# A change to a kernel

A Trainium2 kernel in raw Bass. Each change is traced through the code before it is run; then its result is given, and at the end why.

## The inputs

The reference program's inputs, by name, type and shape:

~~~text
dense_ctx: float32 [2048, 16]
ids: int32 [2048, 39]
tbl_0: float32 [12500, 16]
tbl_1: float32 [1250, 16]
tbl_2: float32 [1250, 16]
tbl_3: float32 [125000, 16]
tbl_4: float32 [1000, 16]
tbl_5: float32 [125000, 16]
tbl_6: float32 [12500, 16]
tbl_7: float32 [1250, 16]
tbl_8: float32 [1250, 16]
tbl_9: float32 [12500, 16]
tbl_10: float32 [12500, 16]
tbl_11: float32 [12500, 16]
tbl_12: float32 [1000, 16]
tbl_13: float32 [1000, 16]
tbl_14: float32 [1000, 16]
tbl_15: float32 [1250, 16]
tbl_16: float32 [125000, 16]
tbl_17: float32 [1250, 16]
tbl_18: float32 [1000, 16]
tbl_19: float32 [1250, 16]
tbl_20: float32 [1250, 16]
tbl_21: float32 [1250, 16]
tbl_22: float32 [12500, 16]
tbl_23: float32 [125000, 16]
tbl_24: float32 [12500, 16]
tbl_25: float32 [1000, 16]
tbl_26: float32 [1000, 16]
tbl_27: float32 [125000, 16]
tbl_28: float32 [12500, 16]
tbl_29: float32 [12500, 16]
tbl_30: float32 [1250, 16]
tbl_31: float32 [1250, 16]
tbl_32: float32 [125000, 16]
tbl_33: float32 [1000, 16]
tbl_34: float32 [125000, 16]
tbl_35: float32 [1000, 16]
tbl_36: float32 [12500, 16]
tbl_37: float32 [125000, 16]
tbl_38: float32 [1000, 16]
W_top1: float32 [208, 512]
b_top1: float32 [512]
W_top2: float32 [512, 256]
b_top2: float32 [256]
W_top3: float32 [256, 1]
L0_rec_W0: float32 [128, 1521]
L0_rec_b0: float32 [128]
L0_rec_W1: float32 [128, 2496]
L0_rec_b1: float32 [128]
~~~

## The kernel

This version passes the check below.

~~~python
import concourse.bass as bass
from concourse import mybir
from contextlib import ExitStack
B, F, D = 2048, 39, 16
H1, L0, L1 = 64, 128, 128
DENSE, N1, N2 = 16, 512, 256
BT = 128
NBT = B // BT
TD = 4
COLS = TD * BT
TPB = D // TD
TILES = NBT * TPB
GROUPS, PER_GROUP, PARTS = 4, 10, 3
EXTRA = 128 - 3 * F
C0 = 6
C1 = (F + 1) // 2
STEPS = [(0, 0), (1, 0), (0, 1), (1, 1), (0, 2)] + [(1, i) for i in range(2, C1 // 2)]
LAST_STEPS = [step for step in STEPS if step[0] == 1]
POOLED = {(1, 2), (1, 5), (1, 8)}
LAG = 5
SUB_LAG = 2
NREP = 3
NZ, NZH, NZP = 4, 8, 3
NLEFT = 2
P_T, P_A = 2, 8
P_E, P_Y1, P_Y0, P_AE, P_SE = P_T - 1, LAG - 1, LAG + 4, P_A - 1, 9
MLP_AT = [(2, 2), (2, 7), (3, 4)]
MLP_OUT_AT = [(q, p - 1) for q, p in MLP_AT]
SUM_FIRST_AT = [(2, 7), (2, 8)]
SUM_REST_AT = [(0, 7), (0, 8), (0, 10), (0, 11), (1, 0), (1, 1), (1, 2), (1, 3)]
LOOKUP_AT = [0, 1, 2, 3, 4, 5, 7, 8, 10, 11]
SPLIT_AT = [0, 1, 4]
P_SQ = 12
ROUND_AT = [3, 6]
def layer0_pairs():
    out = {h: [(h + s) % F for s in range(1, (F + 1) // 2)] for h in range(F)}
    chosen = [k * F // EXTRA for k in range(EXTRA)]
    gained = {s: 0 for s in chosen}
    for h in range(F):
        if h not in gained:
            s = min((x for x in out[h] if x in gained), key=lambda x: gained[x])
            out[h].remove(s)
            out[s].append(h)
            gained[s] += 1
    slots = 3 * C0
    chosen.sort(key=lambda s: -len(out[s]))
    left = [p % F for p in range(3 * F)] + chosen
    chunks = []
    for c in range(C0):
        rows = [out[p % F][3 * c + p // F] for p in range(3 * F)]
        rows += [out[s][slots + c] for s in chosen if slots + c < len(out[s])]
        chunks.append(rows)
    assert len({frozenset((left[p], m)) for rows in chunks for p, m in enumerate(rows)}) == F * (F - 1) // 2
    return left, chunks
def schedule():
    steps = [(0, 0, i) for i in range(C0 // 2)]
    for t in range(TILES):
        here = LAST_STEPS if t == TILES - 1 else STEPS
        steps += [(t + 1 - layer, layer, i) for layer, i in here]
    return steps
def banks():
    users = [(what, t) for t in range(2) for what in ("parts", "left")] + [("step", n) for n in range(C0 // 2)]
    n = C0 // 2
    for t in range(TILES):
        for p in range(len(LAST_STEPS if t == TILES - 1 else STEPS)):
            users.append(("step", n))
            n += 1
            if t + 2 < TILES and p == P_T:
                users.append(("parts", t + 2))
            if t + 2 < TILES and p == P_A:
                users.append(("left", t + 2))
            if t >= TPB and (t % TPB, p) in MLP_AT:
                users.append((f"mlp {MLP_AT.index((t % TPB, p))}", t // TPB - 1))
    return users + [(f"mlp {k}", NBT - 1) for k in range(3)]
def dlrm_cin_program(nc, dense_t, ids, tables, w0_a, w0_b, b0, w1, b1, wt1, bt1, wt2, bt2, wt3,
                     sel_pairs, sel_left, sel_layer1, row_mask, identity, out):
    f32, f32r, bf16, i32 = mybir.dt.float32, mybir.dt.float32r, mybir.dt.bfloat16, mybir.dt.int32
    ALU, ACT = mybir.AluOpType, mybir.ActivationFunctionType
    left, chunks0 = layer0_pairs()
    rows0 = [len(rows) for rows in chunks0]
    order = schedule()
    number = {s: n for n, s in enumerate(order)}
    split_steps = [n for n, (_, layer, i) in enumerate(order) if layer == 1]
    plain_steps = [n for n, (_, layer, i) in enumerate(order) if layer == 0]
    split_rank = {n: k for k, n in enumerate(split_steps)}
    plain_rank = {n: k for k, n in enumerate(plain_steps)}
    STEPS_B = TPB * len(STEPS)
    SPLITS_B = TPB * (C1 // 2)
    users = banks()
    turn = {user: k for k, user in enumerate(users)}
    assert (STEPS_B + 2 * TPB + 3) % NREP == 0
    POOLED_B = TPB * len(POOLED)
    def pooled(n):
        return order[n][1:] in POOLED and order[n][0] > 0
    low_rank = {n: sum(pooled(m) == pooled(n) for m in split_steps[:k])
                for k, n in enumerate(split_steps)}
    assert SPLITS_B % NZ == 0 and SPLITS_B % NZH == 0 and (STEPS_B - SPLITS_B) % NZP == 0 and STEPS_B % 2 == 0
    def count(bt, value, per):
        if isinstance(bt, int):
            return value
        assert value > 0
        return bt * per + (value - per)
    def wait(eng, sem, value):
        if not isinstance(value, int) or value > 0:
            eng.wait_ge(sem, value)
    ctx = ExitStack()
    with ctx:
        def sb(name, shape, dt):
            return ctx.enter_context(nc.sbuf_tensor(name, shape, dt))
        def sem(name):
            return ctx.enter_context(nc.semaphore(name))
        ident = sb("ident", [128, 128], bf16)
        sel0 = sb("sel0", [128, C0, 128], bf16)
        sela = sb("sela", [128, 128], bf16)
        sel1 = sb("sel1", [128, C1, 128], bf16)
        w0s = sb("w0s", [128, C0 + 1, L0], f32)
        wsqh = sb("wsqh", [128, L0], f32r)
        wsql = sb("wsql", [128, L0], f32r)
        w1h = sb("w1h", [128, C1, L1], f32r)
        w1l = sb("w1l", [128, C1, L1], f32r)
        wsq_both = sb("wsq_both", [128, L0], f32r)
        wsq_high = sb("wsq_high", [128, L0], f32r)
        wlast_both = sb("wlast_both", [128, L1], f32r)
        wlast_high = sb("wlast_high", [128, L1], f32r)
        wtmp = sb("wtmp", [128, 2, 128], f32)
        rowmask = sb("rowmask", [128, 4], f32)
        bias0 = sb("bias0", [128, 1], f32)
        bias1 = sb("bias1", [128, 1], f32)
        top1a = sb("top1a", [128, N1], f32)
        top1b = sb("top1b", [128, N1], f32)
        biast1 = sb("biast1", [128, N1 // 128], f32)
        top2 = sb("top2", [128, N1 // 128, N2], f32)
        biast2 = sb("biast2", [128, N2 // 128], f32)
        top3 = sb("top3", [128, N2 // 128], f32)
        idx = [sb(f"idx{k}", [128, F], i32) for k in range(2)]
        rows = [sb(f"rows{k}", [128, GROUPS * PER_GROUP, D], f32) for k in range(2)]
        one = sb("one", [128, 1], f32)
        settled = sb("settled", [1, 1], f32)
        rest1 = sb("rest1", [128, TD, GROUPS, PER_GROUP], f32)
        rest2 = sb("rest2", [128, TD, GROUPS, PER_GROUP], f32)
        parts = sb("parts", [128, TPB, TD, 128], bf16)
        ep = sb("ep", [128, TPB, COLS], bf16)
        left_e = sb("left_e", [128, NLEFT, COLS], f32)
        sq = sb("sq", [128, NLEFT, COLS], f32)
        sqh = sb("sqh", [128, NLEFT, COLS], f32r)
        sql = sb("sql", [128, NLEFT, COLS], f32r)
        y2 = sb("y2", [128, TPB, COLS], f32)
        relu0 = sb("relu0", [128, TPB, COLS], f32)
        relu1 = sb("relu1", [128, TPB, COLS], f32)
        z = sb("z", [128, NZ, 2, COLS], f32)
        zh = sb("zh", [128, NZH, 2, COLS], f32r)
        zl = sb("zl", [128, NZH, 2, COLS], f32r)
        zp = sb("zp", [128, NZP, 2, COLS], f32)
        stage = z[:, :, :, :].rearrange("p s c n -> p (s c n)")
        w1s = stage[:, 0:C1 * L1].rearrange("p (c o) -> p c o", o=L1)
        w0q = stage[:, C1 * L1:(C1 + C0) * L1].rearrange("p (c o) -> p c o", o=L0)
        suma = [sb(f"suma{k}", [128, COLS], f32) for k in range(2)]
        sumb = [sb(f"sumb{k}", [128, COLS], f32) for k in range(2)]
        feat_a = sb("feat_a", [128, BT], f32)
        feat_b = sb("feat_b", [128, BT], f32)
        hid1 = sb("hid1", [128, N1 // 128, BT], f32)
        hid2 = sb("hid2", [128, N2 // 128, BT], f32)
        score = sb("score", [1, BT], f32)
        ps = ctx.enter_context(nc.psum_tensor("ps", [128, 8, 512], f32))
        acc0, acc1 = ps[:, 2 * NREP, :], ps[:, 2 * NREP + 1, :]
        def slot(user):
            k = turn[user] % NREP
            return ps[:, 2 * k:2 * k + 2, :]
        consts_in = sem("consts_in")
        w_in = sem("w_in")
        mlp_in = sem("mlp_in")
        dense_in = sem("dense_in")
        idx_in = [sem(f"idx_in{k}") for k in range(2)]
        gathered = [sem(f"gathered{k}") for k in range(2)]
        zeroed = sem("zeroed")
        folded = sem("folded")
        w_high = sem("w_high")
        w_low = sem("w_low")
        w_ready = sem("w_ready")
        pool_did = sem("pool_did")
        rest_made = sem("rest_made")
        part2_made = sem("part2_made")
        parts_made = sem("parts_made")
        tr_done = sem("tr_done")
        ep_made = sem("ep_made")
        lrep_done = sem("lrep_done")
        left_made = sem("left_made")
        sq_made = sem("sq_made")
        sql_made = sem("sql_made")
        rep_done = sem("rep_done")
        z_made = sem("z_made")
        zh_made = sem("zh_made")
        zl_made = sem("zl_made")
        zl_pool = sem("zl_pool")
        w_done = sem("w_done")
        y2_half = sem("y2_half")
        acc0_read = sem("acc0_read")
        y2_made = sem("y2_made")
        acc1_read = sem("acc1_read")
        relu_read = [sem(f"relu_read{k}") for k in range(2)]
        feat_made = sem("feat_made")
        h1_done = sem("h1_done")
        h1_made = sem("h1_made")
        h2_done = sem("h2_done")
        h2_made = sem("h2_made")
        s_done = sem("s_done")
        s_made = sem("s_made")
        stored = sem("stored")
        out_row = out.rearrange("n o -> o n")
        block = ctx.enter_context(nc.Block())
        CONSTS, WEIGHTS, MLPS = 7, 3, 7
        def read_of(bt, user):
            what, n = user
            made, per = {"step": (z_made, STEPS_B), "parts": (ep_made, TPB), "left": (left_made, TPB),
                         "mlp 0": (h1_made, 1), "mlp 1": (h2_made, 1), "mlp 2": (s_made, 1)}[what]
            return made, count(bt, n + 1, per)
        def low_done(n):
            return (zl_pool, POOLED_B) if pooled(n) else (zl_made, SPLITS_B - POOLED_B)
        @block.sync
        def _(sp):
            for k in range(2):
                sp.dma_start(idx[k][:, :], ids[k * BT:(k + 1) * BT, :]).then_inc(idx_in[k], 16)
            for tile, src in ((ident[:, :], identity), (sel0[:, :, :], sel_pairs), (sela[:, :], sel_left),
                              (sel1[:, :, :], sel_layer1), (rowmask[:, :], row_mask), (bias0[:, :], b0), (bias1[:, :], b1)):
                sp.dma_start(tile, src).then_inc(consts_in, 16)
            for tile, src in ((w0s[:, :, :], w0_a), (w0q[:, :, :], w0_b), (w1s[:, :, :], w1)):
                sp.dma_start(tile, src).then_inc(w_in, 16)
            sp.wait_ge(zeroed, 1)
            sp.dma_start(relu0[0:DENSE, 0, 0:BT], dense_t[:, 0:BT]).then_inc(dense_in, 16)
            for tile, src in ((top1a[:, :], wt1[H1:H1 + L1, :]), (top1b[H1:128, :], wt1[0:H1, :]),
                              (top1b[0:DENSE, :], wt1[H1 + L1:, :]), (biast1[:, :], bt1), (top2[:, :, :], wt2.rearrange("(k p) n -> p k n", p=128)),
                              (biast2[:, :], bt2), (top3[:, :], wt3)):
                sp.dma_start(tile, src).then_inc(mlp_in, 16)
            with sp.Fori(1, NBT // 2) as pair:
                for k in range(2):
                    sp.wait_ge(gathered[k], pair * (16 * F))
                    sp.dma_start(idx[k][:, :], ids[bass.ds((pair * 2 + k) * BT, BT), :]).then_inc(idx_in[k], 16)
            sp.wait_ge(stored, 16 * NBT)
        @block.gpsimd
        def _(pool):
            links = [0]
            per_pair = [0]
            def link(ins):
                links[0] += 1
                ins.then_inc(pool_did, 1)
            def linked(pair):
                if isinstance(pair, int):
                    wait(pool, pool_did, links[0])
                else:
                    pool.wait_ge(pool_did, pair * per_pair[0] + (links[0] - per_pair[0]))
            def settle(pair):
                linked(pair)
                link(nc.gpsimd.tensor_tensor(settled[:, :], one[0:1, :], one[0:1, :], ALU.add))
            def rounded(to, of):
                return nc.gpsimd.tensor_tensor(to, of, one[:, :].unsqueeze(2).unsqueeze(3).to_broadcast(
                    [128, TD, GROUPS, PER_GROUP]), ALU.mult)
            def lookup(k, f):
                pool.indirect_dma_start(rows[k][:, f, :], None, tables[f],
                                        bass.IndirectOffsetOnAxis(ap=idx[k][:, f:f + 1], axis=0))\
                    .then_inc(gathered[k], 16)
            def split(pair, k, q, part, tiles):
                src = rows[k][:, :, q * TD:(q + 1) * TD].rearrange("p (g j) d -> p d g j", g=GROUPS)
                to = [parts[:, q, :, :].rearrange("p d (g r) -> p d g r", g=GROUPS)
                      [:, :, :, n * PER_GROUP:(n + 1) * PER_GROUP] for n in range(PARTS)]
                if part == 0:
                    link(rounded(to[0], src))
                if part == 1:
                    linked(pair)
                    nc.gpsimd.tensor_tensor(rest1[:, :, :, :], src, to[0], ALU.subtract).then_inc(rest_made, 1)
                if part == 2:
                    pool.wait_ge(part2_made, tiles)
                    nc.gpsimd.tensor_tensor(rest2[:, :, :, :], rest1[:, :, :, :], to[1], ALU.subtract)\
                        .then_inc(rest_made, 1)
            relus = [relu0, relu1]
            feats = [feat_b, feat_a]
            def sum_first(l):
                nc.gpsimd.tensor_tensor(suma[l][:, :], relus[l][:, 0, :], relus[l][:, 1, :], ALU.add)\
                    .then_inc(relu_read[l], 1)
            def sum_rest(pair, bt, part):
                l = part % 2
                if part == 0:
                    wait(pool, feat_made, bt * 2)
                if part < 2:
                    nc.gpsimd.tensor_tensor(sumb[l][:, :], relus[l][:, 2, :], relus[l][:, 3, :], ALU.add)\
                        .then_inc(relu_read[l], 1)
                elif part < 4:
                    pool.wait_ge(relu_read[l], bt * 2 + 2)
                    link(nc.gpsimd.tensor_tensor(suma[l][:, :], suma[l][:, :], sumb[l][:, :], ALU.add))
                elif part < 6:
                    linked(pair)
                    link(nc.gpsimd.tensor_tensor(sumb[l][:, 0:2 * BT], suma[l][:, 0:2 * BT],
                                                 suma[l][:, 2 * BT:4 * BT], ALU.add))
                else:
                    linked(pair)
                    nc.gpsimd.tensor_tensor(feats[l][:, :], sumb[l][:, 0:BT], sumb[l][:, BT:2 * BT],
                                            ALU.add).then_inc(feat_made, 1)
            def low_part(n, c):
                if pooled(n):
                    r = split_rank[n]
                    pool.wait_ge(zh_made, c(r + 1, SPLITS_B))
                    if r >= NZH:
                        pool.wait_ge(w_done, c(split_steps[r - NZH] + 1, STEPS_B))
                    nc.gpsimd.tensor_tensor(zl[:, r % NZH, :, :], z[:, r % NZ, :, :],
                                            zh[:, r % NZH, :, :].bitcast(f32), ALU.subtract)\
                        .then_inc(zl_pool, 1)
            def iteration(pair, k, q):
                whole = isinstance(pair, int)
                bt = pair * 2 + k
                bt0 = bt if whole else 2 + k
                t0 = TPB * bt0 + q
                def c(value, per_btile):
                    assert whole or value > 0
                    return value if whole else pair * (2 * per_btile) + (value - 2 * per_btile)
                here = LAST_STEPS if t0 == TILES - 1 else STEPS
                n0 = number[(t0 + 1 - here[0][0], *here[0])]
                for p in range(len(here)):
                    low_part(n0 + p - SUB_LAG, c)
                    f = len(LOOKUP_AT) * q + (LOOKUP_AT.index(p) if p in LOOKUP_AT else F)
                    if f < F and (not whole or bt + 2 < NBT):
                        if f == 0:
                            pool.wait_ge(idx_in[k], c(16 * (bt0 // 2 + 2), 8))
                            pool.wait_ge(parts_made, c(TPB * (bt0 + 1), TPB))
                            settle(pair)
                        lookup(k, f)
                    if p in SPLIT_AT and (not whole or t0 + TPB < TILES):
                        if p == SPLIT_AT[0]:
                            if q == 0:
                                pool.wait_ge(gathered[1 - k], c(16 * F * ((bt0 + 1) // 2 + 1), 8 * F))
                            pool.wait_ge(tr_done, c(t0 + 1, TPB))
                            pool.wait_ge(parts_made, c(t0 + TPB, TPB))
                        split(pair, 1 - k, q, SPLIT_AT.index(p), c(t0 + TPB + 1, TPB))
                    if (q, p) in SUM_REST_AT and bt0 > 0:
                        part = SUM_REST_AT.index((q, p))
                        if part == 0:
                            pool.wait_ge(acc1_read, c(t0, TPB))
                            pool.wait_ge(acc0_read, c(t0, TPB))
                        sum_rest(pair, bt - 1, part)
                    if (q, p) in SUM_FIRST_AT:
                        l = SUM_FIRST_AT.index((q, p))
                        if l == 0:
                            pool.wait_ge(acc1_read, c(t0, TPB))
                            pool.wait_ge(acc0_read, c(t0, TPB))
                            pool.wait_ge(dense_in, c(16 * (bt0 + 1), 16))
                            if bt0 > 0:
                                linked(pair)
                        sum_first(l)
            def both(pair):
                for k in range(2):
                    for q in range(TPB):
                        iteration(pair, k, q)
            nc.gpsimd.memset(one[:, :], 1.0)
            nc.gpsimd.memset(parts[:, :, :, :], 0.0)
            for k in range(2):
                nc.gpsimd.memset(rows[k][:, F:, :], 0.0)
            nc.gpsimd.memset(top1b[:, :], 0.0)
            nc.gpsimd.memset(relu0[:, :, :], 0.0).then_inc(zeroed, 1)
            pool.wait_ge(zeroed, 1)
            pool.wait_ge(idx_in[0], 16)
            for f in range(F):
                lookup(0, f)
            pool.wait_ge(gathered[0], 16 * F)
            for q in range(TPB):
                for part in range(3):
                    if part == 0 and q:
                        pool.wait_ge(parts_made, q)
                    split(0, 0, q, part, q + 1)
            pool.wait_ge(idx_in[1], 16)
            for f in range(F):
                lookup(1, f)
            both(0)
            per_pair[0] = 2 * (TPB + 4 + 1)
            with pool.Fori(1, NBT // 2 - 1) as pair:
                both(pair)
            links[0] += per_pair[0] * (NBT // 2 - 3)
            both(NBT // 2 - 1)
            for n in range(len(order) - SUB_LAG, len(order)):
                low_part(n, lambda value, per_btile: value)
            pool.wait_ge(acc1_read, TILES)
            pool.wait_ge(acc0_read, TILES)
            for part in range(8):
                sum_rest(NBT // 2 - 1, NBT - 1, part)
        def iterations(eng, body):
            for q in range(TPB):
                body(0, q)
            with eng.Fori(1, NBT - 1) as bt:
                for q in range(TPB):
                    body(bt, q)
            for q in range(TPB):
                body(NBT - 1, q)
        @block.tensor
        def _(pe):
            def take_slot(bt, user):
                if turn[user] >= NREP:
                    made, value = read_of(bt, users[turn[user] - NREP])
                    pe.wait_ge(made, value)
                return slot(user)
            def transpose_parts(bt, t):
                tr = take_slot(bt, ("parts", t))
                pe.wait_ge(parts_made, count(bt, t + 1, TPB))
                for d in range(TD):
                    last = nc.tensor.matmul(tr[:, 0, d * BT:(d + 1) * BT], parts[:, t % TPB, d, :], ident[:, :],
                                            start=True, stop=True)
                last.then_inc(tr_done, 1)
            def replicate_left(bt, t):
                lrep = take_slot(bt, ("left", t))
                pe.wait_ge(ep_made, count(bt, t + 1, TPB))
                nc.tensor.matmul(lrep[:, 0, :], sela[:, :], ep[:, t % TPB, :], start=True, stop=True)\
                    .then_inc(lrep_done, 1)
            def replicate(bt, n):
                t, layer, i = order[n]
                rep = take_slot(bt, ("step", n))
                for c in range(2):
                    last = nc.tensor.matmul(rep[:, c, :], (sel1 if layer else sel0)[:, 2 * i + c, :],
                                            ep[:, t % TPB, :], start=True, stop=True)
                last.then_inc(rep_done, 1)
            def products(bt, n):
                t, layer, i = order[n]
                acc = acc1 if layer else acc0
                first, final = i == 0, i == (C1 if layer else C0) // 2 - 1
                if first:
                    wait(pe, acc1_read if layer else acc0_read, count(bt, t, TPB) if t else 0)
                if first and not layer:
                    pe.wait_ge(sql_made, count(bt, t + 1, TPB))
                    nc.tensor.matmul(acc, wsq_both[:, :], sqh[:, t % NLEFT, :], start=True, stop=False)
                    nc.tensor.matmul(acc, wsq_high[:, :], sql[:, t % NLEFT, :], start=False, stop=False)
                if n in split_rank:
                    made, per = low_done(n)
                    pe.wait_ge(made, count(bt, low_rank[n] + 1, per))
                else:
                    pe.wait_ge(z_made, count(bt, n + 1, STEPS_B))
                for c in range(2):
                    chunk = 2 * i + c
                    k = 128 if layer else rows0[chunk]
                    start, stop = first and layer == 1 and c == 0, final and c == 1
                    if n not in split_rank:
                        last = nc.tensor.matmul(acc, w0s[0:k, chunk, :], zp[0:k, plain_rank[n] % NZP, c, :],
                                                start=start, stop=stop)
                        continue
                    s = split_rank[n] % NZH
                    high, low = w1h[:, chunk, :], w1l[:, chunk, :]
                    if chunk == C1 - 1:
                        nc.tensor.matmul(acc, wlast_high[:, :], zl[:, s, c, :], start=False, stop=False)
                        last = nc.tensor.matmul(acc, wlast_both[:, :], zh[:, s, c, :], start=False, stop=stop)
                        continue
                    nc.tensor.matmul(acc, low, zh[:, s, c, :], start=start, stop=False)
                    nc.tensor.matmul(acc, high, zl[:, s, c, :], start=False, stop=False)
                    last = nc.tensor.matmul(acc, high, zh[:, s, c, :], start=False, stop=stop)
                last.then_inc(w_done, 1)
            def iteration(bt, q):
                t = TPB * (bt if isinstance(bt, int) else 1) + q
                here = LAST_STEPS if t == TILES - 1 else STEPS
                n0 = number[(t + 1 - here[0][0], *here[0])]
                for p in range(len(here)):
                    replicate(bt, n0 + p)
                    if n0 + p >= LAG + C0 // 2:
                        products(bt, n0 + p - LAG)
                    if p == P_T and t + 2 < TILES:
                        transpose_parts(bt, t + 2)
                    if p == P_A and t + 2 < TILES:
                        replicate_left(bt, t + 2)
                    if (q, p) in MLP_AT and t >= TPB:
                        mlp_layer(bt, MLP_AT.index((q, p)))
            def mlp_layer(bt, layer):
                b0 = bt if isinstance(bt, int) else 1
                mlp = take_slot(bt, (f"mlp {layer}", b0 - 1))[:, 0, :]
                if layer == 0:
                    pe.wait_ge(mlp_in, 16 * MLPS)
                    pe.wait_ge(feat_made, count(bt, 2 * b0, 2))
                    for m in range(N1 // 128):
                        ms = slice(m * 128, (m + 1) * 128)
                        nc.tensor.matmul(mlp[:, ms], top1b[:, ms], feat_b[:, :], start=True, stop=False)
                        last = nc.tensor.matmul(mlp[:, ms], top1a[:, ms], feat_a[:, :], start=False, stop=True)
                    last.then_inc(h1_done, 1)
                if layer == 1:
                    pe.wait_ge(h1_made, count(bt, b0, 1))
                    for m in range(N2 // 128):
                        ms = slice(m * 128, (m + 1) * 128)
                        for k in range(N1 // 128):
                            last = nc.tensor.matmul(mlp[:, ms], top2[:, k, ms], hid1[:, k, :],
                                                    start=k == 0, stop=k == N1 // 128 - 1)
                    last.then_inc(h2_done, 1)
                if layer == 2:
                    pe.wait_ge(h2_made, count(bt, b0, 1))
                    for k in range(N2 // 128):
                        last = nc.tensor.matmul(mlp[0:1, 0:BT], top3[:, k:k + 1], hid2[:, k, :],
                                                start=k == 0, stop=k == N2 // 128 - 1)
                    last.then_inc(s_done, 1)
            pe.wait_ge(consts_in, 16 * CONSTS)
            for t in range(2):
                transpose_parts(0, t)
                replicate_left(0, t)
            pe.wait_ge(w_ready, 1)
            for n in range(C0 // 2):
                replicate(0, n)
            for n in range(C0 // 2):
                products(0, n)
            iterations(pe, iteration)
            for n in range(len(order) - LAG, len(order)):
                products(0, n)
            for layer in range(3):
                mlp_layer(NBT, layer)
        @block.scalar
        def _(act):
            def high_part(bt, n):
                k = split_rank[n]
                act.wait_ge(z_made, count(bt, n + 1, STEPS_B))
                if k >= NZH:
                    act.wait_ge(w_done, count(bt, split_steps[k - NZH] + 1, STEPS_B))
                nc.scalar.activation(zh[:, k % NZH, :, :], z[:, k % NZ, :, :], ACT.Copy).then_inc(zh_made, 1)
            def parts_out(bt, t):
                act.wait_ge(tr_done, count(bt, t + 1, TPB))
                if t >= TPB:
                    act.wait_ge(rep_done, count(bt, number[(t - TPB, 1, C1 // 2 - 1)] + 1, STEPS_B))
                nc.scalar.activation(ep[:, t % TPB, :], slot(("parts", t))[:, 0, :], ACT.Copy)\
                    .then_inc(ep_made, 1)
            def left_out(bt, t):
                act.wait_ge(lrep_done, count(bt, t + 1, TPB))
                if t >= NLEFT:
                    act.wait_ge(w_done, count(bt, number[(t - NLEFT, 0, C0 // 2 - 1)] + 1, STEPS_B))
                nc.scalar.activation(left_e[:, t % NLEFT, :], slot(("left", t))[:, 0, :], ACT.Copy)\
                    .then_inc(left_made, 1)
            def squares_out(bt, t):
                act.wait_ge(left_made, count(bt, t + 1, TPB))
                if t >= NLEFT:
                    act.wait_ge(sql_made, count(bt, t - NLEFT + 1, TPB))
                nc.scalar.activation(sq[:, t % NLEFT, :], left_e[:, t % NLEFT, :], ACT.Square)
                nc.scalar.activation(sqh[:, t % NLEFT, :], left_e[:, t % NLEFT, :], ACT.Square)\
                    .then_inc(sq_made, 1)
            def round_rest(bt, t, part):
                act.wait_ge(rest_made, count(bt, 2 * t + part, 2 * TPB))
                to = parts[:, t % TPB, :, :].rearrange("p d (g r) -> p d g r", g=GROUPS)
                nc.scalar.activation(to[:, :, :, part * PER_GROUP:(part + 1) * PER_GROUP],
                                     (rest1 if part == 1 else rest2)[:, :, :, :], ACT.Copy)\
                    .then_inc(part2_made if part == 1 else parts_made, 1)
            def layer0_out(bt, t):
                act.wait_ge(w_done, count(bt, number[(t, 0, C0 // 2 - 1)] + 1, STEPS_B))
                if t >= TPB:
                    act.wait_ge(z_made, count(bt, number[(t - TPB, 1, C1 // 2 - 1)] + 1, STEPS_B))
                    act.wait_ge(relu_read[0], count(bt, (t - TPB) // 2 + 1, 2))
                s = t % TPB
                if s == 0 and t:
                    cols = bass.ds((bt + 1) * BT, BT)
                    act.dma_start(relu0[0:DENSE, 0, 0:BT], dense_t[:, cols]).then_inc(dense_in, 16)
                nc.scalar.activation(y2[0:H1, s, :], acc0[0:H1, :], ACT.Relu, bias=bias0[0:H1, :])\
                    .then_inc(y2_half, 1)
                nc.scalar.activation(relu0[H1:128, s, :], acc0[H1:128, :], ACT.Relu, bias=bias0[H1:128, :])\
                    .then_inc(acc0_read, 1)
                act.wait_ge(y2_half, count(bt, t + 1, TPB))
                nc.scalar.activation(y2[H1:128, s, :], y2[0:H1, s, :], ACT.Copy).then_inc(y2_made, 1)
            def layer1_out(bt, t):
                act.wait_ge(w_done, count(bt, number[(t, 1, C1 // 2 - 1)] + 1, STEPS_B))
                if t >= TPB:
                    act.wait_ge(relu_read[1], count(bt, (t - TPB) // 2 + 1, 2))
                nc.scalar.activation(relu1[:, t % TPB, :], acc1, ACT.Relu, bias=bias1[:, :])\
                    .then_inc(acc1_read, 1)
            def iteration(bt, q):
                t = TPB * (bt if isinstance(bt, int) else 1) + q
                here = LAST_STEPS if t == TILES - 1 else STEPS
                n0 = number[(t + 1 - here[0][0], *here[0])]
                for p, step in enumerate(here):
                    if step[0] == 1:
                        high_part(bt, n0 + p)
                    if p == P_E and t + 2 < TILES:
                        parts_out(bt, t + 2)
                    if p == P_Y1 and t > 0:
                        layer1_out(bt, t - 1)
                    if p == P_Y0 and t + 1 < TILES:
                        layer0_out(bt, t + 1)
                    if p == P_AE and t + 2 < TILES:
                        left_out(bt, t + 2)
                    if p == P_SE and t + 2 < TILES:
                        squares_out(bt, t + 2)
                    if p in ROUND_AT and t + TPB < TILES:
                        round_rest(bt, t + TPB, 1 + ROUND_AT.index(p))
                    if (q, p) in MLP_OUT_AT and t >= TPB:
                        mlp_out(bt, MLP_OUT_AT.index((q, p)))
            def mlp_out(bt, layer):
                b0 = bt if isinstance(bt, int) else 1
                mlp = slot((f"mlp {layer}", b0 - 1))[:, 0, :]
                done, made, hid, bias, n = [(h1_done, h1_made, hid1, biast1, N1 // 128),
                                            (h2_done, h2_made, hid2, biast2, N2 // 128),
                                            (s_done, s_made, None, None, 0)][layer]
                act.wait_ge(done, count(bt, b0, 1))
                for m in range(n):
                    last = nc.scalar.activation(hid[:, m, :], mlp[:, m * 128:(m + 1) * 128], ACT.Relu,
                                                bias=bias[:, m:m + 1])
                if layer == 2:
                    if b0 > 1 or b0 is not bt:
                        wait(act, stored, count(bt, 16 * (b0 - 1), 16) if b0 is bt else bt * 16 - 16)
                    last = nc.scalar.activation(score[:, :], mlp[0:1, 0:BT], ACT.Copy)
                last.then_inc(made, 1)
                if layer == 2:
                    act.wait_ge(s_made, count(bt, b0, 1))
                    act.dma_start(out_row[:, bass.ds((bt - 1) * BT, BT)], score[:, :]).then_inc(stored, 16)
            act.wait_ge(mlp_in, 16 * MLPS)
            act.wait_ge(folded, 1)
            nc.scalar.activation(wsqh[:, :], w0s[:, C0, :], ACT.Copy)
            nc.scalar.activation(w1h[:, :, :], w1s[:, :, :], ACT.Copy).then_inc(w_high, 1)
            act.wait_ge(consts_in, 16 * CONSTS)
            for t in range(TPB):
                for part in (1, 2):
                    round_rest(0, t, part)
            for t in range(2):
                parts_out(0, t)
                left_out(0, t)
                squares_out(0, t)
            layer0_out(0, 0)
            iterations(act, iteration)
            layer1_out(NBT - 1, TILES - 1)
            for layer in range(3):
                mlp_out(NBT, layer)
        @block.vector
        def _(dve):
            def pair_products(bt, n):
                t, layer, i = order[n]
                dve.wait_ge(rep_done, count(bt, n + 1, STEPS_B))
                if i == 0:
                    dve.wait_ge(y2_made if layer else left_made, count(bt, t + 1, TPB))
                if n in split_rank:
                    k = split_rank[n]
                    if k >= NZ:
                        low, per = low_done(split_steps[k - NZ])
                        dve.wait_ge(low, count(bt, low_rank[split_steps[k - NZ]] + 1, per))
                    to = z[:, k % NZ, :, :]
                else:
                    k = plain_rank[n]
                    if k >= NZP:
                        dve.wait_ge(w_done, count(bt, plain_steps[k - NZP] + 1, STEPS_B))
                    to = zp[:, k % NZP, :, :]
                factor = (y2[:, t % TPB, :] if layer else left_e[:, t % NLEFT, :]).unsqueeze(1).to_broadcast([128, 2, COLS])
                nc.vector.tensor_tensor(to, slot(("step", n)), factor, ALU.mult).then_inc(z_made, 1)
            def square_low_part(bt, t):
                dve.wait_ge(sq_made, count(bt, t + 1, TPB))
                if t >= NLEFT:
                    dve.wait_ge(w_done, count(bt, number[(t - NLEFT, 0, C0 // 2 - 1)] + 1, STEPS_B))
                s = t % NLEFT
                nc.vector.tensor_tensor(sql[:, s, :], sq[:, s, :], sqh[:, s, :].bitcast(f32), ALU.subtract)\
                    .then_inc(sql_made, 1)
            def low_part(bt, n):
                if n not in split_rank or pooled(n):
                    return
                k = split_rank[n]
                dve.wait_ge(zh_made, count(bt, k + 1, SPLITS_B))
                if k >= NZH:
                    dve.wait_ge(w_done, count(bt, split_steps[k - NZH] + 1, STEPS_B))
                nc.vector.tensor_tensor(zl[:, k % NZH, :, :], z[:, k % NZ, :, :],
                                        zh[:, k % NZH, :, :].bitcast(f32), ALU.subtract).then_inc(zl_made, 1)
            def iteration(bt, q):
                t = TPB * (bt if isinstance(bt, int) else 1) + q
                here = LAST_STEPS if t == TILES - 1 else STEPS
                n0 = number[(t + 1 - here[0][0], *here[0])]
                for n in range(n0, n0 + len(here)):
                    pair_products(bt, n)
                    if n - n0 == P_SQ and t + 2 < TILES:
                        square_low_part(bt, t + 2)
                    low_part(bt, n - SUB_LAG)
            dve.wait_ge(w_in, 16 * WEIGHTS)
            nc.vector.tensor_tensor(w0s[:, 0:C0, :], w0s[:, 0:C0, :], w0q[:, :, :], ALU.add).then_inc(folded, 1)
            dve.wait_ge(w_high, 1)
            nc.vector.tensor_tensor(wsql[:, :], w0s[:, C0, :], wsqh[:, :].bitcast(f32), ALU.subtract)
            nc.vector.tensor_tensor(w1l[:, :, :], w1s[:, :, :], w1h[:, :, :].bitcast(f32), ALU.subtract)\
                .then_inc(w_low, 1)
            dve.wait_ge(consts_in, 16 * CONSTS)
            dve.wait_ge(w_low, 1)
            for k, (high, low, to_both, to_high) in enumerate((
                    (wsqh[:, :], wsql[:, :], wsq_both, wsq_high),
                    (w1h[:, C1 - 1, :], w1l[:, C1 - 1, :], wlast_both, wlast_high))):
                in_high, in_low = rowmask[:, 2 * k:2 * k + 1], rowmask[:, 2 * k + 1:2 * k + 2]
                nc.vector.tensor_scalar(to_high[:, :], high.bitcast(f32), in_high, None, ALU.mult)
                nc.vector.tensor_scalar(wtmp[:, k, :], high.bitcast(f32), in_high, None, ALU.mult)\
                    .then_inc(w_low, 1)
                dve.wait_ge(w_low, 2 + k)
                last = nc.vector.scalar_tensor_tensor(to_both[:, :], low.bitcast(f32), in_low, wtmp[:, k, :],
                                                      ALU.mult, ALU.add)
            last.then_inc(w_ready, 1)
            for t in range(2):
                square_low_part(0, t)
            for n in range(C0 // 2):
                pair_products(0, n)
                low_part(0, n - SUB_LAG)
            iterations(dve, iteration)
            for n in range(len(order) - SUB_LAG, len(order)):
                low_part(NBT - 1, n)
def kernel(**inputs):
    import numpy as np
    import concourse.bacc as bacc
    from concourse.bass_utils import run_bass_kernel_spmd
    bf16 = np.dtype("bfloat16")
    left, chunks0 = layer0_pairs()
    def part_row(f, n):
        return 32 * (f // PER_GROUP) + n * PER_GROUP + f % PER_GROUP
    sel_pairs = np.zeros((128, C0, 128), bf16)
    sel_left = np.zeros((128, 128), bf16)
    sel_layer1 = np.zeros((128, C1, 128), bf16)
    for n in range(PARTS):
        for c, rows in enumerate(chunks0):
            for p, m in enumerate(rows):
                sel_pairs[part_row(m, n), c, p] = 1
        for p, h in enumerate(left):
            sel_left[part_row(h, n), p] = 1
        for m in range(F):
            sel_layer1[part_row(m, n), m // 2, (m % 2) * H1:(m % 2 + 1) * H1] = 1
        sel_layer1[part_row(F - 1, n), C1 - 1, :] = 1
    row_mask = np.zeros((128, 4), np.float32)
    for k, rows in enumerate((F, H1)):
        row_mask[0:rows, 2 * k] = 1
        row_mask[rows:2 * rows, 2 * k + 1] = 1
    w0 = np.asarray(inputs["L0_rec_W0"])
    w0_a = np.zeros((128, C0 + 1, L0), w0.dtype)
    w0_b = np.zeros((128, C0, L0), w0.dtype)
    for c, rows in enumerate(chunks0):
        for p, m in enumerate(rows):
            w0_a[p, c, :] = w0[:, left[p] * F + m]
            w0_b[p, c, :] = w0[:, m * F + left[p]]
    for m in range(F):
        w0_a[m, C0, :] = w0_a[F + m, C0, :] = w0[:, m * F + m]
    w1 = np.asarray(inputs["L0_rec_W1"])
    rows1 = w1.reshape(L1, H1, F).transpose(2, 1, 0)
    w1_c = np.zeros((C1, 2, H1, L1), w1.dtype)
    w1_c.reshape(2 * C1, H1, L1)[0:F] = rows1
    w1_c[C1 - 1, 1] = rows1[F - 1]
    w1_c = w1_c.reshape(C1, 128, L1).transpose(1, 0, 2)
    arrays = {
        "dense_t": np.asarray(inputs["dense_ctx"]).T,
        "ids": np.asarray(inputs["ids"]),
        **{f"tbl_{f}": np.asarray(inputs[f"tbl_{f}"]) for f in range(F)},
        "w0_a": w0_a, "w0_b": w0_b, "b0": np.asarray(inputs["L0_rec_b0"]).reshape(L0, 1),
        "w1": w1_c, "b1": np.asarray(inputs["L0_rec_b1"]).reshape(L1, 1),
        "wt1": np.asarray(inputs["W_top1"]), "bt1": np.asarray(inputs["b_top1"]).reshape(N1 // 128, 128).T,
        "wt2": np.asarray(inputs["W_top2"]), "bt2": np.asarray(inputs["b_top2"]).reshape(N2 // 128, 128).T,
        "wt3": np.asarray(inputs["W_top3"]).reshape(N2 // 128, 128).T,
        "sel_pairs": sel_pairs, "sel_left": sel_left, "sel_layer1": sel_layer1, "row_mask": row_mask,
        "identity": np.eye(128, dtype=np.float32).astype(bf16),
    }
    arrays = {n: np.ascontiguousarray(a) for n, a in arrays.items()}
    nc = bacc.Bacc("TRN2", target_bir_lowering=False, num_devices=1)
    ap = {n: nc.dram_tensor(n, a.shape, mybir.dt.from_np(a.dtype), kind="ExternalInput").ap()
          for n, a in arrays.items()}
    out = nc.dram_tensor("scores", (B, 1), mybir.dt.float32, kind="ExternalOutput").ap()
    dlrm_cin_program(nc, ap["dense_t"], ap["ids"], [ap[f"tbl_{f}"] for f in range(F)], ap["w0_a"], ap["w0_b"],
                     ap["b0"], ap["w1"], ap["b1"], ap["wt1"], ap["bt1"], ap["wt2"], ap["bt2"], ap["wt3"],
                     ap["sel_pairs"], ap["sel_left"], ap["sel_layer1"], ap["row_mask"], ap["identity"], out)
    r = run_bass_kernel_spmd(nc, [arrays], core_ids=[0])
    return r.results[0]["scores"]
~~~

## The check

Each version is built for the chip and then run in the instruction-level simulator with its race detector on. The run must end, and the outputs must be finite and agree with the reference within bounds. A version can fail by a data race, a semaphore race, a deadlock, NaN or inf, wrong values, a read of memory that it has not written, or a refusal by the build. The simulator fills memory that was never written with NaN and refuses most reads of bytes that still belong to an earlier tile.

## Change 1, to the kernel above

~~~diff
--- before.py
+++ after.py
@@ -58,8 +58,18 @@
         here = LAST_STEPS if t == TILES - 1 else STEPS
         steps += [(t + 1 - layer, layer, i) for layer, i in here]
     return steps
+def splits_at(t):
+    late = {0: [], 1: [(4, 6)], 2: [(5, 0), (6, 6)], 3: [(7, 0)]}
+    return late[t] if t < TPB else [(t + TPB, 0)] if t + TPB < TILES else []
+def lookups_at(t, p):
+    at = [(q, x) for q in range(TPB) for x in LOOKUP_AT] if t >= TPB else \
+         [(1, x) for x in range(7, len(STEPS))] + [(q, x) for q in (2, 3) for x in range(len(STEPS))]
+    if (t % TPB, p) not in at or t >= TILES - 2 * TPB:
+        return []
+    j, n = at.index((t % TPB, p)), min(len(at), F)
+    return range(j * F // n, min((j + 1) * F // n, F))
 def banks():
-    users = [(what, t) for t in range(2) for what in ("parts", "left")] + [("step", n) for n in range(C0 // 2)]
+    users = [("parts", 0), ("left", 0)] + [("step", n) for n in range(C0 // 2)] + [("parts", 1), ("left", 1)]
     n = C0 // 2
     for t in range(TILES):
         for p in range(len(LAST_STEPS if t == TILES - 1 else STEPS)):
@@ -91,7 +101,7 @@
     assert (STEPS_B + 2 * TPB + 3) % NREP == 0
     POOLED_B = TPB * len(POOLED)
     def pooled(n):
-        return order[n][1:] in POOLED and order[n][0] > 0
+        return order[n][1:] in POOLED and order[n][0] >= TPB
     low_rank = {n: sum(pooled(m) == pooled(n) for m in split_steps[:k])
                 for k, n in enumerate(split_steps)}
     assert SPLITS_B % NZ == 0 and SPLITS_B % NZH == 0 and (STEPS_B - SPLITS_B) % NZP == 0 and STEPS_B % 2 == 0
@@ -315,20 +325,21 @@
                 n0 = number[(t0 + 1 - here[0][0], *here[0])]
                 for p in range(len(here)):
                     low_part(n0 + p - SUB_LAG, c)
-                    f = len(LOOKUP_AT) * q + (LOOKUP_AT.index(p) if p in LOOKUP_AT else F)
-                    if f < F and (not whole or bt + 2 < NBT):
+                    for f in lookups_at(t0, p):
                         if f == 0:
                             pool.wait_ge(idx_in[k], c(16 * (bt0 // 2 + 2), 8))
                             pool.wait_ge(parts_made, c(TPB * (bt0 + 1), TPB))
                             settle(pair)
                         lookup(k, f)
-                    if p in SPLIT_AT and (not whole or t0 + TPB < TILES):
-                        if p == SPLIT_AT[0]:
-                            if q == 0:
+                    for t, later in splits_at(t0):
+                        if p - later not in SPLIT_AT:
+                            continue
+                        if p - later == SPLIT_AT[0]:
+                            if t % TPB == 0:
                                 pool.wait_ge(gathered[1 - k], c(16 * F * ((bt0 + 1) // 2 + 1), 8 * F))
-                            pool.wait_ge(tr_done, c(t0 + 1, TPB))
-                            pool.wait_ge(parts_made, c(t0 + TPB, TPB))
-                        split(pair, 1 - k, q, SPLIT_AT.index(p), c(t0 + TPB + 1, TPB))
+                            pool.wait_ge(tr_done, c(t + 1 - TPB, TPB))
+                            pool.wait_ge(parts_made, c(t, TPB))
+                        split(pair, 1 - k, t % TPB, SPLIT_AT.index(p - later), c(t + 1, TPB))
                     if (q, p) in SUM_REST_AT and bt0 > 0:
                         part = SUM_REST_AT.index((q, p))
                         if part == 0:
@@ -486,12 +497,13 @@
                                                 start=k == 0, stop=k == N2 // 128 - 1)
                     last.then_inc(s_done, 1)
             pe.wait_ge(consts_in, 16 * CONSTS)
-            for t in range(2):
-                transpose_parts(0, t)
-                replicate_left(0, t)
-            pe.wait_ge(w_ready, 1)
+            transpose_parts(0, 0)
+            replicate_left(0, 0)
             for n in range(C0 // 2):
                 replicate(0, n)
+            transpose_parts(0, 1)
+            replicate_left(0, 1)
+            pe.wait_ge(w_ready, 1)
             for n in range(C0 // 2):
                 products(0, n)
             iterations(pe, iteration)
@@ -570,8 +582,9 @@
                         left_out(bt, t + 2)
                     if p == P_SE and t + 2 < TILES:
                         squares_out(bt, t + 2)
-                    if p in ROUND_AT and t + TPB < TILES:
-                        round_rest(bt, t + TPB, 1 + ROUND_AT.index(p))
+                    for ahead, later in splits_at(t):
+                        if p - later in ROUND_AT:
+                            round_rest(bt, ahead, 1 + ROUND_AT.index(p - later))
                     if (q, p) in MLP_OUT_AT and t >= TPB:
                         mlp_out(bt, MLP_OUT_AT.index((q, p)))
             def mlp_out(bt, layer):
@@ -598,12 +611,14 @@
             nc.scalar.activation(w1h[:, :, :], w1s[:, :, :], ACT.Copy).then_inc(w_high, 1)
             act.wait_ge(consts_in, 16 * CONSTS)
             for t in range(TPB):
-                for part in (1, 2):
-                    round_rest(0, t, part)
-            for t in range(2):
-                parts_out(0, t)
-                left_out(0, t)
-                squares_out(0, t)
+                round_rest(0, t, 1)
+                if 0 < t <= 2:
+                    left_out(0, t - 1)
+                round_rest(0, t, 2)
+                if 0 < t <= 2:
+                    squares_out(0, t - 1)
+                if t < 2:
+                    parts_out(0, t)
             layer0_out(0, 0)
             iterations(act, iteration)
             layer1_out(NBT - 1, TILES - 1)
@@ -673,11 +688,10 @@
                 last = nc.vector.scalar_tensor_tensor(to_both[:, :], low.bitcast(f32), in_low, wtmp[:, k, :],
                                                       ALU.mult, ALU.add)
             last.then_inc(w_ready, 1)
-            for t in range(2):
-                square_low_part(0, t)
+            square_low_part(0, 0)
             for n in range(C0 // 2):
                 pair_products(0, n)
-                low_part(0, n - SUB_LAG)
+            square_low_part(0, 1)
             iterations(dve, iteration)
             for n in range(len(order) - SUB_LAG, len(order)):
                 low_part(NBT - 1, n)
~~~

### Trace

1. The diff, hunk by hunk.
- `splits_at(t)`: when tile splits run (pool, ACT). `lookups_at(t, p)`: which gathers run where.
- `banks()`: parts 1 and left 1 move behind steps 0 to 2 (PSUM slots).
- `pooled(n)`: `order[n][0] > 0` becomes `>= TPB`. It feeds `low_rank` and `low_done`, hence `zl_made`, `zl_pool`, z, zl.
- Pool body: gathers into rows and splits into parts; waits on `idx_in`, `gathered`, `tr_done`, `parts_made`.
- PE prologue: replicate 0..2 ahead of tile 1; `w_ready` wait later.
- ACT loop: rounds follow `splits_at`. ACT prologue: left_out and squares_out interleaved with rounds.
- DVE prologue: `square_low_part(0, 1)` after the pair products; `low_part` calls dropped.

2. Numbers: TILES = 64, STEPS has 13 entries, with (1, i) for i >= 2 at p = i + 3. SPLITS_B = 40, POOLED_B = 12.

3. Do PE and `banks()` agree? The turns are parts0 0, left0 1, steps 2, 3, 4, parts1 5, left1 6. PE issues exactly that order. Step 1 waits `ep_made` 1, step 2 `left_made` 1, parts1 `z_made` 1, left1 `z_made` 2. Step 3 at turn 7 waits for step 2. Iteration 0's p = 0 reads ep[1], covered by `replicate_left(0, 1)` waiting `ep_made` 2. The order agrees.

4. Can the prologue lock? ACT rounds tile 0, then `parts_out(0, 0)` needs `tr_done` 1, and PE has `parts_made` 1. ACT rounds tile 1 and runs left_out(0) and squares_out(0), then `parts_out(0, 1)` needs `tr_done` 2. PE gets there after `z_made` 1. DVE reaches that after `sq_made` 1 and `left_made` 1, both already given. `sql_made` 1 and `w_ready` also follow without tile 1. Pool's tile 2 and 3 splits only need rounds that ACT reaches. The removed DVE `low_part` calls covered n <= 0, and steps 0 to 2 are not split, so they emitted nothing. No cycle.

5. Splits in btile 0. Tile 4 splits at t = 1, p = 6, 7, 10 and rounds at p = 9, 12; PE transposes it at t = 2, p = 2. Tile 5 rounds at t = 2, p = 3, 6, used at t = 3. Tile 6 rounds at t = 2, p = 9, 12, used at t = 4. Tile 7 keeps its place. The pool waits `tr_done >= t - 3` and `parts_made >= t`, protecting parts and rest1/rest2. Part 2 of tile 4 at p = 10 waits `part2_made` 5, given at ACT p = 9. Closed by `pool.wait_ge(parts_made, c(t, TPB))`.

6. Lookups. For t < 4 there are 6 + 26 = 32 places, and `range(j * F // 32, ...)` covers 0..38 once. For t >= 4, n = 39 and each j < 39 gives one f; j = 39 gives none. Gathers stop at t = 56, as `bt + 2 < NBT` did. f == 0 at (1, 7) waits `idx_in[0]` 32 and `parts_made` 4, so btile 0's rows are read out. The gather writes rows[0] while tile 4's split reads rows[1]. Links per pair remain 2 * (4 + 4 + 1) = 18, matching `per_pair`.

7. `pooled`. Are counts still periodic for a loop traced once? Btile 0 now pools nothing: 40 `zl_made`, 0 `zl_pool`. By `pooled`, each later btile has 28 and 12. `count(bt, value, per)` adds 28 or 12 per further trip.

8. Do traced bodies refer back across the btile edge? PE's loop is `Fori(1, NBT - 1)`, traced with t = 4 + q. At q = 0, `products(bt, n0 + p - LAG)` with p = 0..4 names iteration 3's positions 8..12: tile 3, i = 5, 6, 7, 8, 9. `order[n][0] >= TPB` is 3 >= 4, false, so `low_done` returns `(zl_made, 28)` for all five. On trip bt = 2 the same instructions consume tile 7, whose i = 5 and i = 8 the pool computes, raising `zl_pool`. With `> 0`, tile 3 was pooled as tile 7 is, so this mismatch is new.

9. Values on trip bt = 2. Tile 3's i = 5 has low_rank 35, so the wait is `zl_made >= 36 + 28 = 64`. Tile 7's unpooled steps up to i = 7, that is i = 0, 1, 3, 4, 6, 7, give `zl_made` 62, 63, 64, 65, 66, 67. The wait is therefore met by i = 3's low part, and nothing waits for the pool's write of zl for i = 5. Likewise i = 6 waits 65 although its own increment is 66, and i = 7 waits 66 instead of 67.

10. Does another path order the pool's zl write for tile 7, i = 5 before PE's read? `replicate` at iteration 8, p = 0 takes a slot last used three users back, position 10 of iteration 7, so it waits z_made of that step (i = 7). DVE's i = 7 product requires the low part of i = 3; the DVE wait covering i = 5 belongs to i = 9 at position 12, not needed yet. PE's own later waits (`parts_made` at p = 2) come after this read. The `z_made` and w_done chains do not contain that zl_pool increment. No path remains.

11. The same for i = 6: `replicate` at p = 1 reaches z_made of position 11. DVE runs `low_part(bt, n - SUB_LAG)` for position 9 only after that product, so its write of zl is unordered with PE's read too. The engines synchronise only through semaphores, as the Trainium skill's architecture overview states.

12. DVE's backward wait at iteration 8, i = 2 (for tile 7, i = 8) also goes to `zl_made` 67. An intended PE route through rep_done has lost its `zl_pool` wait as well, by step 8.

13. Could these values hang instead? All are at or below the true counts, so every wait is met. Trips 0 and 1 are correctly guarded, and `iterations` with `NBT - 1` is traced with true tiles.

14. Weighing: prologue, slots, gathers and splits close. The fault is the pooled flag of tile 3 standing in for tiles 7, 11 and on, certain from trip 2. Stale zl could also alter low-order values, but the unordered access comes first. The forecast is a data race on zl between the pool (or DVE) write and the PE read.

Verdict before the run: it fails with a data race (chance of passing: 3 in 100).

### Result

The version failed with a data race.

~~~text
RaceCondition: Single-core race (core 0)
READ(zh) without proper synchronization with prior op WRITE(zh) which is Activation instruction #180, but this READ is only synchronized with Activation instructions through #179.
Prior Instruction I-3955 : ACT Activation wait:S[w_done]>=R[Activation_tmp_3877] out=[dt.float32r@zh_set+3072:[[8192, 128], [1, 1024]]] in=[dt.float32@z_set+3072:[[4096, 128], [1, 1024]], 0, 1, 0] func=ActivationFunctionType.Copy  update:S[zh_made]++1
Current Instruction I-2050 :  PE Matmult wait:S[zl_made]>=R[PE_tmp_2047] out=[dt.float32@ps_set+3584:[[4096, 128], [1, 512]]] in=[dt.float32r@zh_set+3072:[[8192, 128], [1, 512]], dt.float32r@w1l_set+1280:[[2560, 128], [1, 128]]] start_tensor_calc=False stop_tensor_calc=False tile_size=(128, 128) tile_position=(0, 0) 
~~~

## Trying a fix

Steps 8 and 9 found it: `w1l_set+1280` is chunk 10, so i = 5, and `zh_set+3072` is slot 3, tile 7's rank 75. PE's `zl_made` wait, traced for tile 3, misses Activation #180. Only the `pooled` threshold needs moving, to include tile 3.

~~~diff
--- before.py
+++ after.py
@@ -102,5 +102,5 @@
     POOLED_B = TPB * len(POOLED)
     def pooled(n):
-        return order[n][1:] in POOLED and order[n][0] >= TPB
+        return order[n][1:] in POOLED and order[n][0] >= TPB - 1
     low_rank = {n: sum(pooled(m) == pooled(n) for m in split_steps[:k])
                 for k, n in enumerate(split_steps)}
~~~

Tile 3 now has the pooled pattern of tile 7. On trip 2 its i = 5 wait becomes `zl_pool` 2 + 12 = 14, exactly tile 7's increment, and i = 9 waits `zl_made` 37 + 28 = 65, also exact. Products, the NZ back wait and lagged low parts reach no tile before 3. Tiles 0 to 2 stay on the vector engine. The pool's three new low parts in iteration 3 follow split waits already satisfiable, so a deadlock is unlikely; a hidden second race is the remaining risk. Chance of passing: 90 in 100.

The patched version passed the check.

The patched version passed in the simulator; it was not run on a chip. The patch cures the fault: the traced wait now names the increment that its later tiles need. It gives up a little of the change, since tile 3's three low parts return to the pool. "the pool's three new low parts in iteration 3" is false: i = 2 and i = 5 run there, but i = 8 runs at iteration 4, p = 0.

## Why change 1 failed

The deciding rule comes from the code: a body traced once needs the same flag for every tile it stands for, those reached backwards by `LAG` included. The first kernel's `> 0` pooled tile 3 as it pooled tile 7, so the wait on `zl_pool` stood behind the pool's own `zh_made` wait. A chip would be exposed too: the Trainium skill's architecture overview says engines synchronise only through semaphores, so PE may read stale `zh`. Not run on a chip.

The trace in hindsight. The trace's forecast of a data race was right. Steps 8 and 9 decided it; their values 64, 65, 66 against own increments 66 (i = 6) and 67 (i = 7) recount correctly. Step 14 is false on the pair: "a data race on zl between the pool (or DVE) write and the PE read". The reported pair is ACT's `zh` write and PE's read, since the first matmul of that chunk takes `zh` before `zl`. The `zl` race follows from the same wrong wait, but no message shows it. The extra mismatches in steps 9, 11 and 12 (i = 6, 7, 8) share the cause, and `>= TPB - 1` removes them. The patched version keeps the prologue, slot, split and gather code of steps 3 to 6 unaltered, and its pass agrees with their closing.

To carry over. When a flag that selects a semaphore is made to depend on tile number, check every tile that a once-traced loop body names, including those reached backwards by a lag, against the tiles it serves on later trips.
